# A change to a kernel

A Trainium2 kernel in raw Bass. Each change is traced through the code before it is run; then its result is given, and at the end why.

## The inputs

From the reference program:

~~~python
kernel_name = 'mk_adaln_attn_ffn_d2_seqx_r4_0ed9b6'
~~~

The reference program's inputs, by name, type and shape:

~~~text
x: float32 [4, 512, 512]
fside_BxSxS_0: float32 [4, 512, 512]
cond_512: float32 [4, 128]
L0_cond_w: float32 [512]
L0_cond_u: float32 [512]
L0_attn_Wq: float32 [512, 2048]
L0_attn_Wk: float32 [512, 2048]
L0_attn_Wv: float32 [512, 2048]
L0_attn_Wg: float32 [512, 48]
L0_attn_Wo: float32 [2048, 512]
L0_cond2_w: float32 [512]
L0_cond2_u: float32 [512]
L0_ffn_router_w: float32 [8, 512]
L0_ffn_gate_w: float32 [8, 352, 512]
L0_ffn_up_w: float32 [8, 352, 512]
L0_ffn_down_w: float32 [8, 512, 352]
L1_cond_w: float32 [512]
L1_cond_u: float32 [512]
L1_attn_w_attn: float32 [512, 1536]
L1_attn_b_attn: float32 [1536]
L1_attn_w_proj: float32 [512, 512]
L1_attn_b_proj: float32 [512]
L1_cond2_w: float32 [512]
L1_cond2_u: float32 [512]
L1_ffn_W0: float32 [2048, 512]
L1_ffn_bias0: float32 [2048]
L1_ffn_W1: float32 [512, 2048]
L1_ffn_bias1: float32 [512]
~~~

## The kernel

This version passes the check below. Parts that the changes do not touch are left out, as marked.

~~~python
from contextlib import ExitStack
import numpy as np
import concourse.bass as bass
from concourse import mybir
ALU = mybir.AluOpType
ACT = mybir.ActivationFunctionType
AX = mybir.AxisListType.X
F32 = mybir.dt.float32
F16 = mybir.dt.float16
BF16 = mybir.dt.bfloat16
I32 = mybir.dt.int32
P = 128
B, T, C = 4, 512, 512
CC = C // P
TT = T // P
# ... lines 16 to 26 left out
E, I = 8, 352
KI = (I + P - 1) // P
NT = B * TT
# ... lines 30 to 32 left out
WSCALE = 64.0
class Tally:
    def __init__(self, sem, start=0):
        self.sem, self.n, self.base = sem, start, 0
# ... lines 37 to 47 left out
        self.nc, self.ctx, self.d = nc, ctx, dram
    def sem(self, name):
        return self.nc.alloc_semaphore(name=name)
# ... lines 51 to 53 left out
    nc, ctx = k.nc, k.ctx
    k.ident = ctx.enter_context(nc.sbuf_tensor("ident", [P, P], F32))
    k.ident_b = ctx.enter_context(nc.sbuf_tensor("ident_b", [P, P], BF16))
    k.causal_b = ctx.enter_context(nc.sbuf_tensor("causal_b", [P, P], BF16))
    k.slot = ctx.enter_context(nc.sbuf_tensor("slot", [P, NT], I32))
    k.weight = ctx.enter_context(nc.sbuf_tensor("weight", [P, NT], F32))
# ... lines 60 to 74 left out
    def __init__(self, k, ctx, name, tiles, slots, raws=1, apart=None):
        nc = k.nc
        self.k, self.tiles, self.raws, self.apart = k, tiles, raws, apart
        def sb(n, s):
            return ctx.enter_context(nc.sbuf_tensor(f"{name}_{n}", s, F32))
# ... lines 80 to 87 left out
        self.stored = [k.sem(f"{name}_stored{i}") for i in range(slots)]
        self.loaded = [k.sem(f"{name}_loaded{i}") for i in range(tiles)]
# ... lines 90 to 95 left out
    def act_load(self, act, tile, b, c, units_done):
        src = self.source(b, c)
        if units_done is not None:
            act.wait_ge(self.s["eukv"], units_done)
        act.dma_start(self.kt[tile][:], src).then_inc(self.loaded[tile], 16)
# ... lines 101 to 194 left out
def wkv_setup(k):
    nc, d, ctx = k.nc, k.d, k.ctx
# ... lines 197 to 199 left out
    with ExitStack() as tmp:
        def sb(n, s):
            return tmp.enter_context(nc.sbuf_tensor("ws_" + n, s, F32))
# ... lines 203 to 206 left out
        less, inv = sb("less", [P, B, UNITS]), sb("inv", [P, B, UNITS])
        loaded, act_step, step = k.sem("ws_loaded"), k.sem("ws_act_step"), Tally(k.sem("ws_dve_step"))
        with nc.Block() as block:
            @block.sync
            def _(sp):
                sp.dma_start(wu[:], d["wu"]).then_inc(loaded, 16)
                sp.dma_start(cond[:].rearrange("p b n -> p (b n)"),
                             d["cond"].partition_broadcast(P)).then_inc(loaded, 16)
            @block.scalar
            def _(act):
                act.wait_ge(loaded, 32)
                act.activation(ew[:], wu[:, 0, :], ACT.Exp).then_inc(act_step, 1)
                act.activation(eu[:], wu[:, 1, :], ACT.Exp).then_inc(act_step, 1)
                act.wait_ge(act_step, 2)
                act.activation(dk[:], ew[:], ACT.Exp, scale=-1.0).then_inc(act_step, 1)
                act.wait_ge(step.sem, 1)
                act.activation(tf[:], csum[:], ACT.Sigmoid).then_inc(act_step, 1)
                act.preload_act_table_set("natural_log_exp_and_others")
# ... lines 225 to 248 left out
def layer0_attn(k):
    nc, d = k.nc, k.d
    G = H0 // CC
    with ExitStack() as ctx:
        def sb(n, s, dt=F32):
            return ctx.enter_context(nc.sbuf_tensor("a0_" + n, s, dt))
        zeros = sb("zeros", [P, C])
        wraw = sb("wraw", [P, 3, CC, D0])
        w16 = sb("w16", [P, 2, 2, 3, CC, D0], F16)
# ... lines 258 to 263 left out
        yf = sb("yf", [P, T])
        y16 = sb("y16", [P, 2, CC, T], F16)
# ... lines 266 to 292 left out
        ps = [ctx.enter_context(nc.psum_tensor(f"ps0_s{i}", [P, 512], F32)) for i in range(3)]
        psq = [ctx.enter_context(nc.psum_tensor(f"ps0_q{i}", [P, 512], F32)) for i in range(2)]
        psv = ctx.enter_context(nc.psum_tensor("ps0_v", [P, 512], F32))
        pso = ctx.enter_context(nc.psum_tensor("ps0_o", [P, 512], F32))
# ... lines 297 to 331 left out
        kept = nc.dram_tensor("wqkv0_split", [H0 + 1] + list(w16.shape[:1]) + list(w16.shape[2:]), F16)
# ... lines 333 to 353 left out
        with nc.Block() as block:
# ... lines 355 to 359 left out
                def keep(h, i):
                    dst = kept[bass.ds(h, 1)].rearrange("a p m k c n -> p (a m) k c n")
                    sp.dma_start(dst, w16[:, i]).then_inc(s[f"w_kept{i}"], 16)
# ... lines 363 to 451 left out
                def y_low(c, n):
                    pool.wait_ge(s["yhi"], n + 1)
                    pool.tensor_tensor(ynew(1, c, n), yf[:], ynew(0, c, n), ALU.subtract).then_inc(s["ylo"], 1)
# ... lines 455 to 477 left out
                        pool.sem_inc(s["y_here"], 16)
# ... lines 479 to 520 left out
                def y_log(n):
                    act.wait_ge(s["x_loaded"], n * 16 + 16)
                    if not (isinstance(n, int) and n == 0):
                        act.wait_ge(s["yf"], n)
                    act.activation(sg[:], xc[:], ACT.Exp, scale=-1.0).then_inc(s["sig_step"], 1)
                    act.wait_ge(s["sig_step"], n + 1)
                    act.activation(sg[:], sg[:], ACT.Ln, bias=1.0).then_inc(s["sig"], 1)
                def y_invert(n):
                    act.wait_ge(s["lsum"], n + 1)
                    act.activation(sg[:], sg[:], ACT.Exp, scale=-1.0).then_inc(s["inv"], 1)
                def y_high(c, n):
                    act.wait_ge(s["yf"], n + 1)
                    act.activation(ynew(0, c, n), yf[:], ACT.Copy).then_inc(s["yhi"], 1)
# ... lines 534 to 728 left out
            def _(dve):
                dve.sem_inc(s["acc"], 1)
                def log_sum(n, u):
                    dve.wait_ge(s["sig"], n + 1)
                    dve.wait_ge(wkv.s["ln"], u + 1)
                    guarded_log(dve, sg[:], wkv.nl[0][:, 1, :], sg[:]).then_inc(s["lsum"], 1)
                def condition(n, b, c):
                    dve.wait_ge(s["inv"], n + 1)
                    if not (isinstance(n, int) and n == 0):
                        dve.wait_ge(s["ylo"], n)
                    conditioned(dve, yf[:], wkv.nl[0][:, 0, :], wkv.constant("fomd", b, c * LAYERS),
                                sg[:]).then_inc(s["yf"], 1)
# ... lines 741 to 814 left out
                def group(b, c, first, output_before):
                    u, u1 = group_units(b, c)
                    bn, it = (b + 1) % B, b * CC + c
                    for i in range(G):
# ... lines 819 to 846 left out
                        if i == 1 and not final(b):
                            log_sum((b + 1) * CC + c, u)
# ... lines 849 to 867 stand in the diff
    with ExitStack() as ctx:
        def sb(n, s, dt=F32):
            return ctx.enter_context(nc.sbuf_tensor("mr_" + n, s, dt))
        wr = sb("wr", [P, CC, E])
        xt = sb("xt", [P, 2, CC, T])
# ... lines 873 to 876 left out
        first = sb("first", [P, E])
# ... lines 878 to 903 left out
        x_loaded = [k.sem(f"mr_x_loaded{i}") for i in range(2)]
        nl_loaded = [k.sem(f"mr_nl_loaded{c}") for c in range(CC)]
        with nc.Block() as block:
            @block.sync
            def _(sp):
                sp.dma_start(wr[:], d["router"]).then_inc(s["router"], 16)
                for b in range(B):
                    if b >= 2:
                        sp.wait_ge(s["rows_ps"], (b - 1) * TT)
                    sp.dma_start(xt[:, b % 2], d["x1"][b].rearrange("c p n -> p c n")).then_inc(x_loaded[b % 2], 16)
                    for c in range(CC):
# ... lines 915 to 923 stand in the diff
# ... lines 924 to 991 left out
            def _(dve):
# ... lines 993 to 1042 left out
                dve.tensor_copy(k.slot[:], slotf[:]).then_inc(s["slots"], 1)
                then(dve.tensor_tensor(past, tile_no[:], ends[:].unsqueeze(1).to_broadcast([P, SLOT_TILES, E]),
                                       ALU.is_ge))
# ... lines 1046 to 1052 stand in the diff
            return ctx.enter_context(nc.sbuf_tensor("me_" + n, s, dt))
        xin = sb("xin", [P, 2, C])
        xT = sb("xT", [P, 2, C])
        sg = sb("sg", [P, I])
        gs = sb("gs", [P, I])
# ... lines 1058 to 1063 stand in the diff
        psa = ctx.enter_context(nc.psum_tensor("pse_a", [P, 512], F32))
        psd = ctx.enter_context(nc.psum_tensor("pse_d", [P, 512], F32))
        s = {n: k.sem("me_" + n) for n in (
# ... lines 1067 to 1070 left out
        UNITS = B * CC
# ... lines 1072 to 1077 left out
        with nc.Block() as block:
            @block.sync
            def _(sp):
                def load(j):
                    if j >= 2:
                        sp.wait_ge(s["x_ps"], j - 1)
                    sp.dma_start(xin[:, j % 2, :], d["slot_x"][j * P:(j + 1) * P, :]).then_inc(s[f"x{j % 2}"], 16)
                def store(j):
                    sp.wait_ge(s["y"], j + 1)
# ... lines 1087 to 1092 stand in the diff
                    store(j)
                for i in range(2):
# ... lines 1095 to 1109 stand in the diff
                def turn_x(j):
# ... lines 1111 to 1153 left out
            def _(act):
# ... lines 1155 to 1157 left out
                def sigmoid(j):
# ... lines 1159 to 1165 left out
                    act.activation(sg[:], sg[:], ACT.Exp, scale=-1.0).then_inc(s["sig"], 1)
                def sums(i):
                    u, step = divmod(i, 4)
                    if step == 0 and u + 1 < UNITS:
# ... lines 1170 to 1180 stand in the diff
                take_x(1)
# ... lines 1182 to 1189 left out
            def _(dve):
# ... lines 1191 to 1221 left out
                for j in range(1, SLOT_TILES):
# ... lines 1223 to 1228 left out
                        mul(j)
# ... lines 1230 to 1340 stand in the diff
        bp = sb("bp", [P, CC])
# ... lines 1342 to 1345 left out
        yf = sb("yf", [P, T])
        y16 = sb("y16", [P, 2, CC, T], F16)
# ... lines 1348 to 1362 left out
        ot16 = sb("ot16", [P, 2, CC, T], F16)
        x3 = sb("x3", [P, CC, T])
# ... lines 1365 to 1372 stand in the diff
        PARTS = ((0, 0), (0, 1), (1, 0))
        wkv = Wkv(k, ctx, "wkv3", 1, 1)
        LAYER = 3
        AHEAD = CC + 1
        UNITS = 2 * CC
# ... lines 1378 to 1385 left out
        def cols(t, j, lo=0, hi=None):
            bank, c0 = score_columns(j)
            hi = P * (j + 1) if hi is None else hi
# ... lines 1389 to 1394 stand in the diff
            @block.sync
            def _(sp):
                def xg(b, c, n):
                    x = d["x2"][bass.ds(b, 1), c].rearrange("a p n -> (a p) n")
                    nl = d["numlog"][2, bass.ds(b, 1), c].rearrange("a p m n -> (a p) m n")
                    if not (isinstance(n, int) and n == CC):
# ... lines 1401 to 1410 stand in the diff
                    sp.wait_ge(s["x3"], b * CC + CC)
                    sp.dma_start(dst, x3[:]).then_inc(s["x3_stored"], 16)
                def stack(n, q, kind):
                    sp.wait_ge(s["qk_low"], n * 2 + kind + 1)
# ... lines 1415 to 1419 left out
                def batch(b, first):
                    for q in range(CC):
                        for kind in range(2):
                            stack(b * CC + q + 1, q + 1, kind)
                        bn, cn = chunk_after(b, q, AHEAD + 1)
# ... lines 1425 to 1445 stand in the diff
                store(B - 1)
                sp.wait_ge(s["x3_stored"], 16 * B)
                sp.wait_ge(s["x_loaded"], 32 * (B * CC + AHEAD + 1 - CC))
                sp.wait_ge(s["stacked"], (B * CC + 1) * 16 * 6)
            @block.gpsimd
            def _(pool):
                def y_low(c, n):
                    pool.wait_ge(s["yhi"], n + 1)
                    y = y_of(n)
                    pool.tensor_tensor(y[:, 1, c, :], yf[:], y[:, 0, c, :], ALU.subtract).then_inc(s["ylo"], 1)
                def v_low(n, q):
                    pool.wait_ge(s["vhi"], n + 1)
                    pool.tensor_tensor(v16[:, q % 2, 1], vf[:], v16[:, q % 2, 0], ALU.subtract).then_inc(s["vlo"], 1)
                def qk_low(n, kind):
# ... lines 1460 to 1473 stand in the diff
                        if q % 2 == 0 and (q or not first):
# ... lines 1475 to 1485 stand in the diff
                with pool.Fori(1, B) as b:
# ... lines 1487 to 1489 left out
            def _(act):
# ... lines 1491 to 1497 stand in the diff
                    act.activation(sg[:, side, :], x, ACT.Exp, scale=-1.0).then_inc(s["sig_step"], 1)
                    act.wait_ge(s["sig_step"], n + 1)
                    act.activation(sg[:, side, :], sg[:, side, :], ACT.Ln, bias=1.0).then_inc(s["sig"], 1)
                def y_invert(n, side):
                    act.wait_ge(s["lsum"], n + 1)
                    act.activation(sg[:, side, :], sg[:, side, :], ACT.Exp, scale=-1.0).then_inc(s["inv"], 1)
                def y_high(c, n):
                    act.wait_ge(s["yf"], n + 1)
                    act.activation(y_of(n)[:, 0, c, :], yf[:], ACT.Copy).then_inc(s["yhi"], 1)
# ... lines 1507 to 1531 left out
                def turned_high(h, i):
                    for bank, width in ((0, 512), (1, 512), (2, 256)):
                        act.wait_ge(s["turned"], h * 3 + bank + 1)
                        act.activation(t16[:, i % 2, 0, bank, 0:width], ps[i % 2][bank][:, 0:width],
                                       ACT.Copy).then_inc(s["thi"], 1)
                act.preload_act_table_set("natural_log_exp_and_others")
# ... lines 1538 to 1568 stand in the diff
                                if q % 2:
                                    wkv.act_load(act, 0, *unit_after(b, q)[1], unit_after(b, q)[0])
# ... lines 1571 to 1581 stand in the diff
# ... lines 1582 to 1588 left out
                act.wait_ge(wkv.stored[0], 16 * UNITS)
# ... lines 1590 to 1607 stand in the diff
# ... lines 1608 to 1616 left out
                def turn(h, i):
                    pe.wait_ge(s["expd"], h * TT + TT)
                    for bank, tiles in ((0, (0,)), (1, (1, 3)), (2, (2,))):
                        for m in tiles:
                            _, c0 = turned_columns(m)
                            for j in range(m, TT):
                                mm = pe.transpose(ps[i % 2][bank][:, c0 + (j - m) * P:c0 + (j - m + 1) * P],
                                                  cols(ef[:, i % 2], j, m * P, (m + 1) * P), k.ident[:])
                        mm.then_inc(s["turned"], 1)
# ... lines 1626 to 1631 stand in the diff
# ... lines 1632 to 1642 left out
                def output(co):
                    for c in range(CC):
                        for n, (op, wpart) in enumerate(PARTS):
# ... lines 1646 to 1653 stand in the diff
                project_v(0, 0)
                scores(0, 0, 0)
                def batch(b, first):
                    for q in range(CC):
                        it = b * CC + q
                        qn = (q + 1) % CC
                        for i in range(HPC):
# ... lines 1661 to 1668 stand in the diff
# ... lines 1669 to 1694 left out
                            if i == 1:
# ... lines 1696 to 1699 left out
                                project_qk(it + 1, qn, 1)
# ... lines 1701 to 1706 stand in the diff
# ... lines 1707 to 1719 left out
            def _(dve):
                def numlog(n):
                    return nl0[:, n] if isinstance(n, int) and n < CC else nlc[:]
                def log_sum(n, side):
                    dve.wait_ge(s["sig"], n + 1)
                    if isinstance(n, int) and n < CC:
                        dve.wait_ge(s["first_nl"], 16)
                    guarded_log(dve, sg[:, side, :], numlog(n)[:, 1, :], sg[:, side, :]).then_inc(s["lsum"], 1)
                def condition(n, side, b, c):
                    dve.wait_ge(s["inv"], n + 1)
                    if not (isinstance(n, int) and n == 0):
                        dve.wait_ge(s["ylo"], n)
                    conditioned(dve, yf[:], numlog(n)[:, 0, :], wkv_at(b, c), sg[:, side, :]).then_inc(s["yf"], 1)
# ... lines 1733 to 1766 left out
                def output(b, co):
                    dve.wait_ge(s["proj"], b * CC + co + 1)
                    if co == 0:
# ... lines 1770 to 1789 stand in the diff
                        for i in range(HPC):
# ... lines 1791 to 1800 left out
                            if last_output:
# ... lines 1802 to 1810 stand in the diff
# ... lines 1811 to 1818 left out
                            if i >= 2 and q % 2:
# ... lines 1820 to 1825 stand in the diff
# ... lines 1826 to 1832 left out
def layer1_ffn(k):
    nc, d = k.nc, k.d
    with ExitStack() as ctx:
        def sb(n, s, dt=F32):
            return ctx.enter_context(nc.sbuf_tensor("f_" + n, s, dt))
        NQ = 4
        HN, CN = F // NQ, C // NQ
# ... lines 1840 to 1842 left out
        w1 = sb("w1", [P, 2, NQ, NF, CN], F16)
        b0 = sb("b0", [P, NF])
        b1 = sb("b1", [P, CC])
        xt = sb("xt", [P, 2, CC, T])
        nl = sb("nl", [P, CC, 2, T])
        yf = sb("yf", [P, CC, T])
# ... lines 1849 to 1859 left out
        UNITS = (B - FIRST) * CC
# ... lines 1861 to 1865 left out
        def split_piece(i, part):
            return w0[:, part, i] if i < NQ else w1[:, part, i - NQ]
# ... lines 1868 to 1908 left out
            def _(pool):
                for u in range(UNITS):
                    wkv.pool_prepare(pool, u, u)
                    if u % CC == 0:
                        pool.wait_ge(s["y"], (FIRST + u // CC) * CC)
                    wkv.join(pool, u, 0, 0)
# ... lines 1915 to 2062 left out
    inv = np.float32(1.0) / np.float32(10000.0) ** (np.arange(half, dtype=np.float32) / np.float32(half))
# ... lines 2064 to 2066 left out
    scale = np.float32(D0 ** -0.5)
# ... lines 2068 to 2077 left out
    down = np.zeros((E, KI * P, C), np.float32)
# ... lines 2079 to 2126 left out
~~~

## The check

Each version is built for the chip and then run in the instruction-level simulator with its race detector on. The run must end, and the outputs must be finite and agree with the reference within bounds. A version can fail by a data race, a semaphore race, a deadlock, NaN or inf, wrong values, a read of memory that it has not written, or a refusal by the build. The simulator fills memory that was never written with NaN and refuses most reads of bytes that still belong to an earlier tile.

## Change 1, to the kernel above

~~~diff
--- before.py
+++ after.py
@@ -849,19 +849,24 @@
                 rope(0, 0)
                 rope(0, 1)
                 run(dve, group, lambda: [output(B * CC - 1, co, B * CC) for co in range(CC)])
+EARLY = 6
+EARLY_PIECES = 6
 class ExpertWeights:
     def __init__(self, k, ctx):
         self.gate_up = ctx.enter_context(k.nc.sbuf_tensor("gate_up", [P, E, 2, CC, I], F32))
         self.down = ctx.enter_context(k.nc.sbuf_tensor("down", [P, E, KI, C], F32))
         self.loaded = [k.sem(f"expert_loaded{e}") for e in range(E)]
+        self.d = k.d
+    def load(self, sp, e):
+        sp.dma_start(self.gate_up[:, e], self.d["gate_up"][:, e]).then_inc(self.loaded[e], 16)
+        sp.dma_start(self.down[:, e], self.d["down"][:, e]).then_inc(self.loaded[e], 16)
 def moe_and_attention(k):
-    with ExitStack() as ctx:
-        w = ExpertWeights(k, ctx)
-        moe_route(k, w)
-        moe_experts(k, w)
-    with ExitStack() as ctx:
-        w = Layer1Weights(k, ctx)
-        moe_combine(k, w)
+    with ExitStack() as outer:
+        with ExitStack() as ctx:
+            experts = ExpertWeights(k, ctx)
+            moe_route(k, experts)
+            w = Layer1Weights(k, outer)
+            moe_experts(k, experts, w)
         layer1_attn(k, w)
 def moe_route(k, w):
     nc, d = k.nc, k.d
@@ -915,9 +920,8 @@
                         if b:
                             sp.wait_ge(s["y"], (b - 1) * CC + c + 1)
                         sp.dma_start(nl[:, c], d["numlog"][1, b, c]).then_inc(nl_loaded[c], 16)
-                for e in range(E):
-                    sp.dma_start(w.gate_up[:, e], d["gate_up"][:, e]).then_inc(w.loaded[e], 16)
-                    sp.dma_start(w.down[:, e], d["down"][:, e]).then_inc(w.loaded[e], 16)
+                for e in range(EARLY):
+                    w.load(sp, e)
             @block.gpsimd
             def _(pool):
                 pool.memset(ones[:], 1.0).then_inc(s["const"], 1)
@@ -1046,7 +1050,7 @@
                 then(dve.tensor_reduce(expertf[:], past, AX, ALU.add))
                 then(dve.tensor_scalar(expertf[:], expertf[:], float(E - 1), None, ALU.min))
                 then(dve.tensor_copy(k.tile_expert[:], expertf[:]))
-def moe_experts(k, w):
+def moe_experts(k, w, w1):
     nc, d = k.nc, k.d
     with ExitStack() as ctx:
         def sb(n, s, dt=F32):
@@ -1058,6 +1062,7 @@
         a = sb("a", [P, 2, KI * P])
         aT = sb("aT", [P, KI * P])
         yo = sb("yo", [P, 2, C])
+        raw = sb("raw", [P, CC, P])
         psx = ctx.enter_context(nc.psum_tensor("pse_x", [P, 512], F32))
         psg = ctx.enter_context(nc.psum_tensor("pse_g", [P, 512], F32))
         psu = ctx.enter_context(nc.psum_tensor("pse_u", [P, 512], F32))
@@ -1087,6 +1092,8 @@
                     sp.dma_start(d["slot_y"][j * P:(j + 1) * P, :], yo[:, j % 2, :]).then_inc(s[f"stored{j % 2}"], 16)
                 load(0)
                 load(1)
+                for e in range(EARLY, E):
+                    w.load(sp, e)
                 for j in range(SLOT_TILES):
                     if j + 2 <= SLOT_TILES:
                         load(j + 2)
@@ -1095,15 +1102,21 @@
                     sp.wait_ge(s[f"stored{i}"], 16 * ((SLOT_TILES + 1 - i) // 2))
             @block.gpsimd
             def _(pool):
-                for e in range(E):
+                def ready(e):
                     pool.wait_ge(w.loaded[e], 32)
                     pool.sem_inc(s["experts"], 1)
+                for e in range(EARLY):
+                    ready(e)
                 wkv.pool_ekv(pool, 0, 0)
+                for e in range(EARLY, E):
+                    ready(e)
                 for u in range(UNITS):
                     wkv.pool_eukv(pool, u % 2, u)
                     if u + 1 < UNITS:
                         wkv.pool_ekv(pool, (u + 1) % 2, u + 1)
                     wkv.join(pool, u, u % 2, u // 2)
+                    if u % 2 and u // 2 < EARLY_PIECES:
+                        w1.pool_low(pool, raw, u // 2)
             @block.tensor
             def _(pe):
                 pe.wait_ge(s["a_pad"], 1)
@@ -1170,11 +1183,16 @@
                         wkv.act_prepare(act, (u + 1) % 2, u + 1, (u + 1) // 2 + 1)
                     if step == 1 and u + 2 < UNITS:
                         wkv.act_load(act, u % 2, (u + 2) // CC, (u + 2) % CC, u + 1)
+                    if step == 1 and u % 2 == 0 and 0 < u // 2 < EARLY_PIECES:
+                        w1.act_load(act, raw, u // 2)
+                    if step == 1 and u % 2 and u // 2 < EARLY_PIECES:
+                        w1.act_split(act, raw, u // 2)
                     if step == 3:
                         wkv.act_log(act, u, u % 2, *unit(u), u // 2)
                         wkv.act_store(act, u, u % 2, LAYER, u // CC, u % CC)
                 for tile in range(2):
                     wkv.act_load(act, tile, 0, tile, None)
+                w1.act_load(act, raw, 0)
                 take_x(0)
                 wkv.act_prepare(act, 0, 0, 1)
                 sigmoid(0)
@@ -1230,111 +1248,44 @@
                     out(j - 1)
                 take_a(last)
                 out(last)
-def moe_combine(k, w):
-    nc, d = k.nc, k.d
-    with ExitStack() as ctx:
-        def sb(n, s, dt=F32):
-            return ctx.enter_context(nc.sbuf_tensor("mc_" + n, s, dt))
-        got = sb("got", [P, NT, C])
-        yw = sb("yw", [P, 2, C])
-        xt = sb("xt", [P, 2, CC, T])
-        ps = [ctx.enter_context(nc.psum_tensor(f"psc_{i}", [P, 512], F32)) for i in range(2)]
-        s = {n: k.sem("mc_" + n) for n in ("x0", "x1", "weighted", "turned", "x2", "stored")}
-        gathered = [k.sem(f"mc_gathered{b}") for b in range(B)]
-        with nc.Block() as block:
-            @block.gpsimd
-            def _(pool):
-                for i in range(NT):
-                    pool.indirect_dma_start(got[:, i, :], None, d["slot_y"],
-                                            bass.IndirectOffsetOnAxis(ap=k.slot[:, i:i + 1], axis=0)
-                                            ).then_inc(gathered[i // TT], 16)
-                w.pool_split(pool)
-            @block.scalar
-            def _(act):
-                w.act_split(act)
-            @block.sync
-            def _(sp):
-                for b in range(B):
-                    if b >= 2:
-                        sp.wait_ge(s["stored"], 16 * (b - 1))
-                    sp.dma_start(xt[:, b % 2], d["x1"][b].rearrange("c p n -> p c n")).then_inc(s[f"x{b % 2}"], 16)
-                    if b >= 1:
-                        sp.wait_ge(s["x2"], TT * b)
-                        sp.dma_start(d["x2"][b - 1].rearrange("c p n -> p c n"), xt[:, (b - 1) % 2]).then_inc(s["stored"], 16)
-                sp.wait_ge(s["x2"], TT * B)
-                sp.dma_start(d["x2"][B - 1].rearrange("c p n -> p c n"), xt[:, (B - 1) % 2]).then_inc(s["stored"], 16)
-                sp.wait_ge(s["stored"], 16 * B)
-            @block.tensor
-            def _(pe):
-                for i in range(NT):
-                    pe.wait_ge(s["weighted"], i + 1)
-                    if i >= 2:
-                        pe.wait_ge(s["x2"], i - 1)
-                    for c in range(CC):
-                        mm = pe.transpose(ps[i % 2][:, c * P:(c + 1) * P], yw[:, i % 2, c * P:(c + 1) * P], k.ident[:])
-                    mm.then_inc(s["turned"], 1)
-            @block.vector
-            def _(dve):
-                def weigh(i):
-                    dve.wait_ge(gathered[i // TT], 16 * TT)
-                    if i >= 2:
-                        dve.wait_ge(s["turned"], i - 1)
-                    dve.tensor_scalar(yw[:, i % 2, :], got[:, i, :], k.weight[:, i:i + 1], None,
-                                      ALU.mult).then_inc(s["weighted"], 1)
-                weigh(0)
-                for i in range(NT):
-                    if i + 1 < NT:
-                        weigh(i + 1)
-                    b, t = divmod(i, TT)
-                    if t == 0:
-                        dve.wait_ge(s[f"x{b % 2}"], 16 * (b // 2 + 1))
-                    dve.wait_ge(s["turned"], i + 1)
-                    x = xt[:, b % 2, :, t * P:(t + 1) * P]
-                    dve.tensor_tensor(x, ps[i % 2][:].rearrange("p (c n) -> p c n", c=CC), x, ALU.add).then_inc(s["x2"], 1)
 class Layer1Weights:
+    KINDS = 3
     def __init__(self, k, ctx):
-        def sb(n, s, dt=F32):
-            return ctx.enter_context(k.nc.sbuf_tensor("w1_" + n, s, dt))
         self.k = k
-        self.raw = sb("raw", [P, 2, 3, CC, P])
-        self.w16 = sb("w16", [P, 2, CC, 3, CC, P], F16)
-        self.wp = sb("wp", [P, CC, C])
-        self.wp16 = sb("wp16", [P, 2, CC, C], F16)
-        self.s = {n: k.sem("w1_" + n) for n in ("raw0", "raw1", "w64", "whi", "wlo")}
-    def act_split(self, act):
-        s, d = self.s, self.k.d
-        def load(n):
-            if n < CC:
-                if n >= 2:
-                    act.wait_ge(s["wlo"], n - 1)
-                act.dma_start(self.raw[:, n % 2], d["wqkv1"][n]).then_inc(s[f"raw{n % 2}"], 16)
-        act.dma_start(self.wp[:], d["wp1"]).then_inc(s["raw0"], 16)
-        load(0)
-        load(1)
-        for n in range(CC):
-            act.wait_ge(s[f"raw{n % 2}"], (n // 2 + 1 + (n % 2 == 0)) * 16)
-            src = self.raw[:, n % 2]
-            act.activation(src, src, ACT.Copy, scale=WSCALE).then_inc(s["w64"], 1)
-            act.wait_ge(s["w64"], n + 1)
-            act.activation(self.w16[:, 0, n], src, ACT.Copy).then_inc(s["whi"], 1)
-            load(n + 2)
-        act.activation(self.wp[:], self.wp[:], ACT.Copy, scale=WSCALE).then_inc(s["w64"], 1)
-        act.wait_ge(s["w64"], CC + 1)
-        act.activation(self.wp16[:, 0], self.wp[:], ACT.Copy).then_inc(s["whi"], 1)
-    def pool_split(self, pool):
-        s = self.s
-        for n in range(CC):
-            pool.wait_ge(s["whi"], n + 1)
-            pool.tensor_tensor(self.w16[:, 1, n], self.raw[:, n % 2], self.w16[:, 0, n],
-                               ALU.subtract).then_inc(s["wlo"], 1)
-        pool.wait_ge(s["whi"], CC + 1)
-        pool.tensor_tensor(self.wp16[:, 1], self.wp[:], self.wp16[:, 0], ALU.subtract).then_inc(s["wlo"], 1)
+        self.w16 = []
+        self.s = {n: k.sem("w1_" + n) for n in ("raw", "w64", "whi", "wlo")}
+        for n in range(CC // 2):
+            self.add(ctx, n, "right")
+    def add(self, ctx, n, side):
+        self.w16.append(ctx.enter_context(
+            self.k.nc.sbuf_tensor(f"w1_w16_{n}", [P, 2, self.KINDS, CC, P], F16, side=side)))
+    def part(self, p, part):
+        return self.w16[p // self.KINDS][:, part, p % self.KINDS]
+    def act_load(self, act, raw, p):
+        if p:
+            act.wait_ge(self.s["wlo"], p)
+        act.dma_start(raw[:], self.k.d["wqkv1"][p // self.KINDS][:, p % self.KINDS]).then_inc(self.s["raw"], 16)
+    def act_split(self, act, raw, p):
+        act.wait_ge(self.s["raw"], p * 16 + 16)
+        act.activation(raw[:], raw[:], ACT.Copy, scale=WSCALE).then_inc(self.s["w64"], 1)
+        act.wait_ge(self.s["w64"], p + 1)
+        act.activation(self.part(p, 0), raw[:], ACT.Copy).then_inc(self.s["whi"], 1)
+    def pool_low(self, pool, raw, p):
+        pool.wait_ge(self.s["whi"], p + 1)
+        pool.tensor_tensor(self.part(p, 1), raw[:], self.part(p, 0), ALU.subtract).then_inc(self.s["wlo"], 1)
 def layer1_attn(k, w):
     nc, d = k.nc, k.d
     with ExitStack() as ctx:
         def sb(n, s, dt=F32):
             return ctx.enter_context(nc.sbuf_tensor("a1_" + n, s, dt))
-        w16, wp16 = w.w16, w.wp16
+        for n in range(CC // 2, CC):
+            w.add(ctx, n, "left")
+        w16 = w.w16
+        wp16 = sb("wp16", [P, 2, CC, C], F16)
+        raw = sb("raw", [P, CC, P])
+        wp_raw = raw[:].rearrange("p c n -> p (c n)")
+        got = sb("got", [P, 2 * TT, C])
+        xm = sb("xm", [P, CC, T])
         bqk = sb("bqk", [P, 3, CC])
         bq = sb("bq", [P, CC])
         bv = sb("bv", [P, C])
@@ -1365,8 +1316,10 @@
         ps = [[ctx.enter_context(nc.psum_tensor(f"ps1_{a}{i}", [P, 512], F32)) for i in range(3)] for a in range(2)]
         pso = ctx.enter_context(nc.psum_tensor("ps1_o", [P, 512], F32))
         psp = ctx.enter_context(nc.psum_tensor("ps1_p", [P, 512], F32))
+        gathered = [k.sem(f"a1_gathered{b}") for b in range(B)]
         s = {n: k.sem("a1_" + n) for n in (
-            "fixed", "biased", "first_x", "first_nl", "x_loaded", "sig_step", "sig", "lsum", "inv", "yf", "yhi", "ylo", "y_here",
+            "x1_first", "x1_here", "weighted", "moved", "x2", "x2_stored", "wp_raw", "wp64", "wp_hi", "wp_lo",
+            "fixed", "biased", "first_nl", "x_loaded", "sig_step", "sig", "lsum", "inv", "yf", "yhi", "ylo", "y_here",
             "bq", "qproj", "q", "q_hi", "kproj", "k", "k_hi", "qk_low", "parts_out", "stacked", "vproj", "vf", "vhi", "vlo", "scores", "nmax", "expd",
             "turned", "thi", "tlo", "pv", "rsum", "o", "ot_ps", "ot_hi", "ot_lo", "proj", "x3", "x3_loaded", "x3_stored")}
         SCALE = float(np.float32(1.0) / np.sqrt(np.float32(D1)))
@@ -1389,6 +1342,14 @@
             return t[bank][:, c0 + lo:c0 + hi] if isinstance(t, list) else t[:, bank, c0 + lo:c0 + hi]
         def chunk_after(b, q, n):
             return (b + (q + n) // CC) % B, (q + n) % CC
+        def pieces(q):
+            first = EARLY_PIECES + 3 * q
+            return range(first, min(first + 3, CC * w.KINDS + CC))
+        def bank_of(i):
+            return ps[1][i % 2] if i < 2 * TT else pso
+        def x2_tile(i):
+            b, t = divmod(i, TT)
+            return (xm if b else x3)[:, :, t * P:(t + 1) * P]
         def y_of(n):
             return y16 if isinstance(n, int) and n < CC else ynext
         with nc.Block() as block:
@@ -1401,10 +1362,16 @@
                         sp.wait_ge(s["yf"], n)
                     sp.dma_start(xc[:], x).then_inc(s["x_loaded"], 16)
                     sp.dma_start(nlc[:], nl).then_inc(s["x_loaded"], 16)
+                def keep(b):
+                    sp.wait_ge(s["x2"], b * TT + TT)
+                    sp.dma_start(d["x2"][b].rearrange("c p n -> p c n"), (xm if b else x3)[:]).then_inc(s["x2_stored"], 16)
+                def take_x1(b):
+                    if b >= 2:
+                        sp.wait_ge(s["x2_stored"], b * 16)
+                    sp.dma_start(xm[:], d["x1"][b].rearrange("c p n -> p c n")).then_inc(s["x1_here"], 16)
                 def residual(b):
                     x = d["x2"][bass.ds(b, 1)].rearrange("a c p n -> p (a c) n")
-                    if not isinstance(b, int):
-                        sp.wait_ge(s["x3_stored"], b * 16)
+                    sp.wait_ge(s["x3_stored"], b * 16)
                     sp.dma_start(x3[:], x).then_inc(s["x3_loaded"], 16)
                 def store(b):
                     dst = d["x3"][bass.ds(b, 1)].rearrange("a c p n -> p (a c) n")
@@ -1425,21 +1392,30 @@
                         xg(bn, cn, b * CC + q + (AHEAD + 1))
                         if q == 0 and not first:
                             store(b - 1)
-                        if q == 1:
+                        if first and q < 2:
+                            keep(q + 2)
+                            if q == 0:
+                                take_x1(3)
+                        if q == 1 and not first:
                             residual(b)
                         if q == 2:
                             sp.wait_ge(s["vproj"], b * CC + CC)
                             sp.wait_ge(s["ylo"], b * CC + 2 * CC)
                             sp.dma_start(y16[:], ynext[:]).then_inc(s["y_here"], 16)
-                sp.dma_start(x3[:], d["x2"][0].rearrange("c p n -> p c n")).then_inc(s["first_x"], 16)
+                sp.dma_start(x3[:], d["x1"][0].rearrange("c p n -> p c n")).then_inc(s["x1_first"], 16)
+                take_x1(1)
                 sp.dma_start(nl0[:], d["numlog"][2, 0].rearrange("c p m n -> p c m n")).then_inc(s["first_nl"], 16)
                 sp.dma_start(bqk[:], d["bqkv1"]).then_inc(s["fixed"], 16)
                 sp.dma_start(bv[:], d["bv1"].partition_broadcast(P)).then_inc(s["fixed"], 16)
                 sp.dma_start(bp[:], d["bp1"]).then_inc(s["fixed"], 16)
+                keep(0)
+                keep(1)
+                sp.wait_ge(s["x2_stored"], 32)
                 xg(1, 0, CC)
-                xg(1, 1, CC + 1)
+                take_x1(2)
                 for kind in range(2):
                     stack(0, 0, kind)
+                xg(1, 1, CC + 1)
                 batch(0, True)
                 with sp.Fori(1, B) as b:
                     batch(b, False)
@@ -1460,14 +1436,31 @@
                     pool.wait_ge(s["k_hi" if kind else "q_hi"], n + 1)
                     pool.tensor_tensor(qk16[:, kind, 1], qkf[:, kind], qk16[:, kind, 0],
                                        ALU.subtract).then_inc(s["qk_low"], 1)
+                def gather(i):
+                    if i >= 2 * TT:
+                        pool.wait_ge(s["moved"], i - 2 * TT + 1)
+                    pool.indirect_dma_start(got[:, i % (2 * TT), :], None, d["slot_y"],
+                                            bass.IndirectOffsetOnAxis(ap=k.slot[:, i:i + 1], axis=0)
+                                            ).then_inc(gathered[i // TT], 16)
+                def wp_low(c):
+                    pool.wait_ge(s["wp_hi"], c + 1)
+                    pool.tensor_tensor(wp16[:, 1, c], wp_raw, wp16[:, 0, c], ALU.subtract).then_inc(s["wp_lo"], 1)
+                def low_piece(p):
+                    if p < CC * w.KINDS:
+                        w.pool_low(pool, raw, p)
+                    else:
+                        wp_low(p - CC * w.KINDS)
+                for i in range(2 * TT):
+                    gather(i)
                 for n in range(CC):
                     y_low(n, n)
+                    gather(2 * TT + n)
                 pool.wait_ge(s["ylo"], CC)
                 pool.sem_inc(s["y_here"], 16)
-                y_low(0, CC)
                 qk_low(0, 0)
                 qk_low(0, 1)
                 v_low(0, 0)
+                y_low(0, CC)
                 def batch(b, first):
                     for q in range(CC):
                         it = b * CC + q
@@ -1475,11 +1468,24 @@
                             before = unit_before(b, q)[0]
                             wkv.join(pool, before, 0, before)
                         qk_low(it + 1, 0)
+                        if first:
+                            low_piece(pieces(q)[0])
+                        if first and q == 0:
+                            for i in range(3 * TT, 4 * TT):
+                                gather(i)
                         if q % 2 == 0:
                             wkv.pool_ekv(pool, 0, unit(b, q)[0])
                         qk_low(it + 1, 1)
-                        y_low(chunk_after(0, q, AHEAD)[1], it + AHEAD)
+                        if first and len(pieces(q)) > 1:
+                            low_piece(pieces(q)[1])
+                        late = first and q == 0
+                        if not late:
+                            y_low(chunk_after(0, q, AHEAD)[1], it + AHEAD)
                         v_low(it + 1, q + 1)
+                        if first and len(pieces(q)) > 2:
+                            low_piece(pieces(q)[2])
+                        if late:
+                            y_low(chunk_after(0, q, AHEAD)[1], it + AHEAD)
                         if q % 2 == 0:
                             wkv.pool_eukv(pool, 0, unit(b, q)[0])
                 batch(0, True)
@@ -1491,7 +1497,7 @@
                 def y_log(n, side):
                     if isinstance(n, int) and n < CC:
                         x = x3[:, n, :]
-                        act.wait_ge(s["first_x"], 16)
+                        act.wait_ge(s["x2"], TT)
                     else:
                         x = xc[:]
                         act.wait_ge(s["x_loaded"], n * 32 - 32 * (CC - 1))
@@ -1538,31 +1544,60 @@
                 wkv.act_load(act, 0, 0, 0, None)
                 y_log(0, 0)
                 wkv.act_prepare(act, 0, 0, 1)
-                for n in range(CC + 1):
-                    if n < CC:
+                def load_piece(p):
+                    if p < CC * w.KINDS:
+                        w.act_load(act, raw, p)
+                    elif p < CC * w.KINDS + CC:
+                        c = p - CC * w.KINDS
+                        act.wait_ge(w.s["wlo"], CC * w.KINDS)
+                        if c:
+                            act.wait_ge(s["wp_lo"], c)
+                        act.dma_start(wp_raw, d["wp1"][:, c]).then_inc(s["wp_raw"], 16)
+                def split_piece(p):
+                    if p < CC * w.KINDS:
+                        w.act_split(act, raw, p)
+                    else:
+                        c = p - CC * w.KINDS
+                        act.wait_ge(s["wp_raw"], c * 16 + 16)
+                        act.activation(wp_raw, wp_raw, ACT.Copy, scale=WSCALE).then_inc(s["wp64"], 1)
+                        act.wait_ge(s["wp64"], c + 1)
+                        act.activation(wp16[:, 0, c], wp_raw, ACT.Copy).then_inc(s["wp_hi"], 1)
+                for n in range(CC):
+                    if n + 1 < CC:
                         y_log(n + 1, (n + 1) % 2)
                     y_invert(n, n % 2)
-                    y_high(n % CC, n)
+                    y_high(n, n)
+                load_piece(EARLY_PIECES)
                 act.wait_ge(s["bq"], 1)
                 take_q(0, 0)
                 take_k(0, 0)
                 v_high(0, 0)
+                y_log(CC, 0)
                 exps(0, 0)
+                y_invert(CC, 0)
+                y_high(0, CC)
                 def batch(b, first):
                     for q in range(CC):
                         it = b * CC + q
                         for i in range(HPC):
                             h = b * H1 + (q * HPC + i)
+                            late = first and q == 0
+                            if first and i and i - 1 < len(pieces(q)):
+                                load_piece(pieces(q)[i - 1] + 1)
                             if i == 1 and (q or not first):
                                 ot_high(it - 1, (q - 1) % CC)
                             turned_high(h, i)
                             exps(h + 1, i + 1)
                             if i == 0:
-                                y_log(it + AHEAD, (q + AHEAD) % 2)
+                                if not late:
+                                    y_log(it + AHEAD, (q + AHEAD) % 2)
                                 take_q(it + 1, (q + 1) % CC)
                             if i == 1:
                                 take_k(it + 1, (q + 1) % CC)
-                                y_invert(it + AHEAD, (q + AHEAD) % 2)
+                                if late:
+                                    y_log(it + AHEAD, (q + AHEAD) % 2)
+                                else:
+                                    y_invert(it + AHEAD, (q + AHEAD) % 2)
                                 if q % 2 == 0 and (q or not first):
                                     before, (ub, uc) = unit_before(b, q)
                                     wkv.act_log(act, before, 0, ub, column(uc), before)
@@ -1571,11 +1606,18 @@
                             if i == 2:
                                 if q == CC - 1:
                                     act.wait_ge(s["y_here"], b * 16 + 32)
-                                y_high((q + AHEAD) % CC, it + AHEAD)
+                                if late:
+                                    y_invert(it + AHEAD, (q + AHEAD) % 2)
+                                else:
+                                    y_high((q + AHEAD) % CC, it + AHEAD)
                                 v_high(it + 1, q + 1)
                                 if q % 2 == 0 and (q or not first):
                                     before, (ub, uc) = unit_before(b, q)
                                     wkv.act_store(act, before, 0, LAYER, ub, uc)
+                            if i == 3 and late:
+                                y_high(AHEAD % CC, AHEAD)
+                            if first and i < len(pieces(q)):
+                                split_piece(pieces(q)[i])
                             if i == 3 and q % 2:
                                 after = unit_after(b, q)[0]
                                 wkv.act_prepare(act, 0, after, after + 1)
@@ -1590,18 +1632,33 @@
                 act.wait_ge(wkv.loaded[0], 16 * (UNITS + 1))
             @block.tensor
             def _(pe):
+                def move(i):
+                    pe.wait_ge(s["weighted"], i + 1)
+                    if i >= 2 * TT:
+                        pe.wait_ge(s["o"], i - 2 * TT)
+                    elif i >= 2:
+                        pe.wait_ge(s["x2"], i - 1)
+                    for c in range(CC):
+                        mm = pe.transpose(bank_of(i)[:, c * P:(c + 1) * P], got[:, i % (2 * TT), c * P:(c + 1) * P], k.ident[:])
+                    mm.then_inc(s["moved"], 1)
                 def project_qk(n, q, kind):
+                    if isinstance(n, int) and CC // 2 <= n < CC:
+                        pe.wait_ge(w.s["wlo"], n * w.KINDS + kind + 1)
                     for c in range(CC):
+                        if isinstance(n, int) and n + kind == 0:
+                            pe.wait_ge(s["ylo"], c + 1)
                         for m, (yp, wpart) in enumerate(PARTS):
-                            mm = pe.matmul(psp[:], w16[:, wpart, q, kind, c, :], y16[:, yp, c, :],
+                            mm = pe.matmul(psp[:], w16[q][:, wpart, kind, c, :], y16[:, yp, c, :],
                                            start=c + m == 0, stop=c == CC - 1 and m == 2)
                     mm.then_inc(s["kproj" if kind else "qproj"], 1)
                 def project_v(n, q):
+                    if isinstance(n, int) and CC // 2 <= n < CC:
+                        pe.wait_ge(w.s["wlo"], n * w.KINDS + 3)
                     for t in range(TT):
                         for c in range(CC):
                             for m, (yp, wpart) in enumerate(PARTS):
                                 mm = pe.matmul(psp[:, t * P:(t + 1) * P], y16[:, yp, c, t * P:(t + 1) * P],
-                                               w16[:, wpart, q, 2, c, :], start=c + m == 0,
+                                               w16[q][:, wpart, 2, c, :], start=c + m == 0,
                                                stop=c == CC - 1 and m == 2)
                     mm.then_inc(s["vproj"], 1)
                 def scores(h, q, i):
@@ -1626,6 +1683,8 @@
                 def values(h, q, i):
                     if not (isinstance(h, int) and h == 0):
                         pe.wait_ge(s["o"], h)
+                    if isinstance(h, int) and h < 2 * TT:
+                        pe.wait_ge(s["x2"], 2 * TT + h + 1)
                     for j in range(TT):
                         for m in range(j + 1):
                             bank, c0 = turned_columns(m)
@@ -1646,8 +1705,10 @@
                             mm = pe.matmul(psp[:], wp16[:, wpart, c, co * P:(co + 1) * P], ot16[:, op, c, :],
                                            start=c + n == 0, stop=c == CC - 1 and n == 2)
                     mm.then_inc(s["proj"], 1)
+                for i in range(2 * TT):
+                    move(i)
+                project_qk(0, 0, 0)
                 pe.wait_ge(s["y_here"], 16)
-                project_qk(0, 0, 0)
                 pe.wait_ge(s["q"], 1)
                 project_qk(0, 0, 1)
                 pe.wait_ge(s["k"], 1)
@@ -1661,8 +1722,11 @@
                             h = b * H1 + (q * HPC + i)
                             last_output = i == 3 and q == 0 and not first
                             if last_output:
+                                pe.wait_ge(s["wp_lo"], CC)
                                 pe.wait_ge(s["vf"], it + 2)
                                 output(0)
+                            if first and h == 0:
+                                pe.wait_ge(s["x2"], 2 * TT)
                             pe.wait_ge(s["tlo"], h * 3)
                             if i < HPC - 1:
                                 if i == 0:
@@ -1701,6 +1765,8 @@
                             if i == 2:
                                 pe.wait_ge(s["k"], it + 2)
                                 project_v(it + 1, qn)
+                            if first and h < 2 * TT:
+                                move(2 * TT + h)
                             if last_output:
                                 pe.wait_ge(s["x3"], (b - 1) * CC + 3)
                                 output(3)
@@ -1770,20 +1836,46 @@
                         dve.wait_ge(s["biased"], b * 2 + 2)
                     dve.scalar_tensor_tensor(out=x3[:, co, :], in0=psp[:], scalar=1.0 / WSCALE,
                                              in1=x3[:, co, :], op0=ALU.mult, op1=ALU.add).then_inc(s["x3"], 1)
+                def weigh(i):
+                    dve.wait_ge(gathered[i // TT], 16 * TT)
+                    dve.tensor_scalar(got[:, i % (2 * TT), :], got[:, i % (2 * TT), :], k.weight[:, i:i + 1], None,
+                                      ALU.mult).then_inc(s["weighted"], 1)
+                def add_moved(i):
+                    dve.wait_ge(s["moved"], i + 1)
+                    if i % TT == 0:
+                        if i < TT:
+                            dve.wait_ge(s["x1_first"], 16)
+                        else:
+                            dve.wait_ge(s["x1_here"], 16 * (i // TT))
+                    x = x2_tile(i)
+                    dve.tensor_tensor(x, bank_of(i)[:].rearrange("p (c n) -> p c n", c=CC), x, ALU.add).then_inc(s["x2"], 1)
                 def add_bias(b, first):
-                    dve.wait_ge(s["x3_loaded"], b * 16 + 16)
+                    if isinstance(b, int):
+                        dve.wait_ge(s["x2"], TT)
+                        dve.wait_ge(s["x2_stored"], 16)
+                    else:
+                        dve.wait_ge(s["x3_loaded"], b * 16)
                     for co in range(first, first + 2):
                         i = dve.tensor_scalar(x3[:, co, :], x3[:, co, :], bp[:, co:co + 1], None, ALU.add)
                     i.then_inc(s["biased"], 1)
-                log_sum(0, 0)
-                for n in range(CC + 1):
-                    if n < CC:
-                        log_sum(n + 1, (n + 1) % 2)
-                    condition(n, n % 2, n // CC, n % CC)
                 dve.wait_ge(s["fixed"], 48)
                 dve.tensor_scalar(bq[:], bqk[:, 0, :], SCALE, None, ALU.mult).then_inc(s["bq"], 1)
+                weigh(0)
+                for i in range(TT):
+                    weigh(i + 1)
+                    add_moved(i)
+                log_sum(0, 0)
+                for n in range(CC):
+                    if n + 1 < CC:
+                        log_sum(n + 1, (n + 1) % 2)
+                    if TT + n + 1 < 2 * TT:
+                        weigh(TT + n + 1)
+                    add_moved(TT + n)
+                    condition(n, n % 2, 0, n)
                 take_v(0, 0)
+                log_sum(CC, 0)
                 maxima(0, 0)
+                condition(CC, 0, 1, 0)
                 def batch(b, first):
                     for q in range(CC):
                         it = b * CC + q
@@ -1802,9 +1894,10 @@
                                 output(b - 1, 2)
                             if i or q or not first:
                                 out(h - 1, q if i else q + 1, (i - 1) % HPC)
-                            if i == 0:
+                            late = first and q == 0
+                            if i == late:
                                 log_sum(it + AHEAD, (q + AHEAD) % 2)
-                            if i == 1:
+                            if i == 1 + late:
                                 condition(it + AHEAD, (q + AHEAD) % 2, *chunk_after(b, q, AHEAD))
                             u, (ub, uc) = unit(b, q)
                             if i == 1 and q % 2 == 0:
@@ -1820,6 +1913,9 @@
                                 wkv.dve_backward(dve, u, ub, column(uc), i - 2)
                             if last_output:
                                 output(b - 1, 3)
+                            if first and h < 2 * TT:
+                                weigh(2 * TT + h)
+                                add_moved(2 * TT + h)
                             if i == 3:
                                 if q >= 2:
                                     add_bias(b, (q - 2) * 2)
~~~

### Trace

1. Hunks in order.
 - `ExpertWeights.load`: experts 0–5 are loaded in `moe_route`, 6–7 in `moe_experts`; sems `expert_loaded{e}`.
 - `Layer1Weights`: `w16` becomes a list, entries 0–1 on side "right", 2–3 in `layer1_attn`; pieces 0–5 are split in `moe_experts` through `raw`.
 - `moe_combine` is removed. Its gather, weigh, transpose and add move into `layer1_attn`: `got` with 8 slots, `xm`, `x3`, banks `ps[1][0..1]` and `pso`.
 - sp gets `keep`, `take_x1`, sems `x2_stored`, `x1_here`, `x1_first`; `residual(0)` goes.
 - pool gets `gather`, `wp_low`, `low_piece`; act gets `load_piece`, `split_piece`; some chunk work is delayed by `late`.
 - PE gets `move`, and waits on `w.s["wlo"]`, `x2`, `wp_lo`; DVE gets `weigh`, `add_moved`.

2. Experts. Each `loaded[e]` gets two increments of 16, and pool waits for 32, the full sum. Experts 6 and 7 are issued before the `store` loop, with no wait beyond `load(0)` and `load(1)`, so nothing circular arises.

3. Early pieces. For p=1 the load is at u=2 step 1 and waits `wlo` ≥ 1, raised by `pool_low(0)` after `join` of u=1. The store for u=1 is issued by act at step 3 of u=1, before that wait. The split of p=0 is at u=1 step 1. The last piece, p=5, is loaded at u=10, split at u=11, lowered at u=11. `raw` is rewritten only after `wlo`, and that closes its reuse.

4. Late pieces. `pieces(0)`=6,7,8; `pieces(1)`=9,10,11; `pieces(2)`=12,13,14; `pieces(3)`=15. Pieces 12–15 are wp columns 0–3. Can act and pool block each other at q=0? Act i=0 runs `take_q`, then split 6. Pool runs `qk_low(1,0)`, then low 6. Act i=1 loads 7 after `wlo` 7, then `take_k`, split 7. Pool runs `qk_low(1,1)`, low 7. Act i=2 loads 8, `v_high`, split 8. Pool runs `v_low`, low 8, and only then the late `y_low`, which needs act i=3. Act i=3 first needs `wlo` 9, already given by low 8. No cycle. At q=3 `load_piece(16)` does nothing. PE for chunk 2 waits `wlo` 7, 8, 9; for chunk 3, 10, 11, 12; wp is awaited by `wp_lo` ≥ 4.

5. Gather slots. Gathers 0–7 fill `got`; gather 8+n waits `moved` ≥ n+1, so the transpose of that slot has read it. Gathers 12–15 wait for 5..8, and reuse slots 4–7. Each `gathered[b]` is waited at 64, the full sum of four DMAs. `slot_y` was stored in the earlier block, whose sp waits on `stored` at its end.

6. Banks. Moves 0–7 alternate `ps[1][0]` and `ps[1][1]`; move i waits `x2` ≥ i−1, so the add of i−2 has left the bank. Scores for head 1 follow `pe.wait_ge(s["x2"], 2 * TT)`. Moves 8–15 use `pso`: move 8+h waits `o` ≥ h, and `values(h)` waits `x2` ≥ 9+h. This needs `values(h)` to follow the move in iteration h; its call site is left out. DVE runs `out(h-1)` before `add_moved(8+h)`, consistent with that order.

7. Startup cycle. `xg(1,1,CC+1)` waits `yf` ≥ 5, thus `condition(CC)`, after `maxima(0,0)`; both `stack(0,0,kind)` calls precede it. `late` moves `log_sum(5)` and `y_log(5)` together to i=1, the condition and invert to i=2, `y_high` to i=3. The chain holds.

8. `x2_stored`. `keep(0)` and `keep(1)` may be in flight together; could DVE's wait for 16 pass on a mix? `add_bias(0)` comes at q=2; before it DVE waited on `sig` for chunk 4, which follows `xg(1,0,CC)`, issued after sp waited for 32. So both stores had landed.

9. DRAM `x2`. It was formerly complete before the attention block, by `sp.wait_ge(s["stored"], 16 * B)`. Now each batch needs its own order. x2[1]: sp waited 32 before the first `xg`. x2[2]: first read by xg at b=0, q=2 (`chunk_after(0,2,6)` = (2,0)); `take_x1(3)` waited for 48 at q=0. x2[3]: `keep(3)` is issued at b=0, q=1 and raises `x2_stored` to 64. First read: b=1, q=2, `chunk_after` gives (3,0), so `xg` loads `d["x2"][3]`, chunk 0. Its waits are only `yf`. `residual(3)` later waits only `x3_stored`.

10. Does any line wait for 64? `x2_stored` is a new name, so every use is in the diff: `take_x1` (32 and 48), sp's 32, DVE's 16. None asks 64, and the closing sp waits omit it too. The reads are a batch later, so data would probably be there in time. Could the shared sp queue close it? The Trainium skill, on DMA, says two DMAs through one queue are not ordered and that a reader must wait on the first one's completion semaphore. It also says semaphore writes are strongly ordered behind earlier writes of the same engine, so later full completions on all 16 engines would in practice cover it; whether a detector credits that is not shown.

11. x3 and xm. `residual(1)` waits `x3_stored` 16, and `add_bias` waits `x3_loaded` b*16, matching a first load at b=1. `take_x1(b)` for b ≥ 2 waits for the preceding store out of `xm`. SBUF totals cannot be formed from the printed lines.

12. Weighing: deadlock, slot and bank suspicions close. The open place is the store of x2[3] by `keep(3)` against the loads in `xg` at b=1 and `residual(3)`, with the removed full-store wait not replaced for the last batch. Values would most likely be right, so the forecast is a DRAM data race; the residual doubt is indirect ordering through the queue.

Verdict before the run: it fails with a data race (chance of passing: 42 in 100).

### Result

The version passed the check. It also gave the right result on a Trainium2 chip.

## Why change 1 passed

A near version deadlocked:

~~~text
DeadlockException: Deadlock detected!
simulate(): machine quiescent with 23 timeline(s) still parked — deadlock:
  core 0 I-14697: parked on SemWait { wait: SyncWait { sync_type: semaphore, id: 194, ant_name: Some("a1_yf"), wait_mode: sem_ge_imm, wait_value: Some(6), wait_reg: None }, receive_overhead_ns: 0 }
  core 0 I-15037: parked on SemWait { wait: SyncWait { sync_type: semaphore, id: 137, ant_name: Some("w1_whi"), wait_mode: sem_ge_imm, wait_value: Some(8), wait_reg: None }, receive_overhead_ns: 35 }
[cut]
~~~

From that version to this one:

~~~diff
--- before.py
+++ after.py
@@ -1469,4 +1469,6 @@
                             wkv.join(pool, before, 0, before)
                         qk_low(it + 1, 0)
+                        if first:
+                            low_piece(pieces(q)[0])
                         if first and q == 0:
                             for i in range(3 * TT, 4 * TT):
@@ -1475,9 +1477,14 @@
                             wkv.pool_ekv(pool, 0, unit(b, q)[0])
                         qk_low(it + 1, 1)
-                        if first:
-                            for p in pieces(q):
-                                low_piece(p)
-                        y_low(chunk_after(0, q, AHEAD)[1], it + AHEAD)
+                        if first and len(pieces(q)) > 1:
+                            low_piece(pieces(q)[1])
+                        late = first and q == 0
+                        if not late:
+                            y_low(chunk_after(0, q, AHEAD)[1], it + AHEAD)
                         v_low(it + 1, q + 1)
+                        if first and len(pieces(q)) > 2:
+                            low_piece(pieces(q)[2])
+                        if late:
+                            y_low(chunk_after(0, q, AHEAD)[1], it + AHEAD)
                         if q % 2 == 0:
                             wkv.pool_eukv(pool, 0, unit(b, q)[0])
@@ -1575,9 +1582,11 @@
                         for i in range(HPC):
                             h = b * H1 + (q * HPC + i)
+                            late = first and q == 0
+                            if first and i and i - 1 < len(pieces(q)):
+                                load_piece(pieces(q)[i - 1] + 1)
                             if i == 1 and (q or not first):
                                 ot_high(it - 1, (q - 1) % CC)
                             turned_high(h, i)
                             exps(h + 1, i + 1)
-                            late = first and q == 0
                             if i == 0:
                                 if not late:
@@ -1610,6 +1619,4 @@
                             if first and i < len(pieces(q)):
                                 split_piece(pieces(q)[i])
-                            if first and i and i - 1 < len(pieces(q)):
-                                load_piece(pieces(q)[i - 1] + 1)
                             if i == 3 and q % 2:
                                 after = unit_after(b, q)[0]
~~~

The easiest place to break is the handshake over the single buffer `raw` at q=0, where `pieces(0)` is 6, 7, 8.

In the near version, act at i=1 ran `split_piece(pieces(q)[i])`, the split of 7, before `load_piece(pieces(q)[i - 1] + 1)`, the load of 7. The split waits `act.wait_ge(self.s["raw"], p * 16 + 16)`, 128 for p=7. Only that later load on the same in-order queue brings the count there. Act therefore blocks itself. Pool then parks in `pool_low` for piece 7 on `w1_whi` 8, as printed. The wait on `a1_yf` 6 is likely sp's `xg` with n=6. Act's own wait is cut from the message.

This version puts the load at the top of the iteration, before the split. Load 7 then waits `wlo` 7 before `take_k`, so `low_piece(pieces(q)[0])` must precede `qk_low(it + 1, 1)`, and it does. Load 8 at i=2 needs low 7, which needs nothing of act later than `take_k` and split 7 of i=1. Load 9 at i=3 needs low 8, which stands before the late `y_low`, whose `y_high` comes only later at i=3. Without these pool moves the moved load would likely close new cycles (not run). The rule is in the code: each queue runs in order, and a wait cannot depend on a later instruction of its own queue.

The trace in hindsight. Step 12 forecast a race that was not there; steps 9 and 10 stopped short of the order that prevents it. "Its waits are only `yf`" names the wait of `xg` but does not follow it back. The read of x2[3] at b=1, q=2 is `xg` with n=12, which waits `yf` 12, so `condition` for chunk 11. That follows `y_log(11)`, which waits `x_loaded` 256, the full count of the eight pairs n=4 to 11. The loads for n=8 to 11 were issued on sp after `keep(3)`.

The Trainium skill (DMA) says the semaphore increment is strongly ordered and lands only after every earlier write of that SDMA engine. The 128-partition tiles likely give k=16, so full counts cover the store on every engine. Step 10 stated this rule and then set it aside because the detector's credit for it was not shown; it did not look for the later completions that the reader waits for. How the detector credited the order is not shown.

Step 4 traced the act and pool order correctly, but did not single out load before split as the riskiest place; step 12 was right to close the deadlock suspicion.

To carry over. When loads, splits and subtractions through one buffer are interleaved into two in-order queues, check that each load is issued before the split that waits for it, and that the release it waits for needs nothing later on its own queue. Before calling a missing DMA wait a race, follow the reader's waits back to full completions of later DMAs on the same queue and the same engines.
